# Low-rank path regrouped: one wide c1 matmul over interleaved xfT hi/lo, new t_parts and c2T row layout, split t semaphores

A Trainium2 kernel in raw Bass, reviewed for correctness before it was run.

## The reference

~~~python
import numpy as np
import jax
import jax.numpy as jnp
def _softmax(x, axis=-1):
    return jax.nn.softmax(x, axis=axis)
def _gelu(x):
    return jax.nn.gelu(x, approximate=True)
def _silu(x):
    return jax.nn.silu(x)
def _sigmoid(x):
    return jax.nn.sigmoid(x)
def _layernorm(x, axis=-1, eps=1e-05):
    m = jnp.mean(x, axis=axis, keepdims=True)
    v = jnp.var(x, axis=axis, keepdims=True)
    return (x - m) / jnp.sqrt(v + eps)
def _scatter_add(tgt, idx, src, axis=0):
    return tgt.at[idx].add(src)
def _segment_sum(src, seg, n):
    return jax.ops.segment_sum(src, seg, n)
kernel_name = 'mk_flamingo_gated_d1_seqx_r8_e96fe5'
def setup_inputs(seed: int=0):
    np.random.seed(seed)
    _w = jnp.asarray
    def _rec_inputs():
        import jax
        import jax.numpy as jnp
        _rk = jax.random.key(seed)
        x = -0.0003929 + 0.9999 * jax.random.normal(jax.random.fold_in(_rk, 1), (16, 64, 512), jnp.float32)
        _lenS = 64 - jax.random.randint(jax.random.fold_in(_rk, 7), (16,), 0, max(1, 64 // 4) + 1, jnp.int32)
        _lenS2 = 64 - jax.random.randint(jax.random.fold_in(_rk, 8), (16,), 0, max(1, 64 // 4) + 1, jnp.int32)
        _ctx_1024P = jax.random.normal(jax.random.fold_in(_rk, 11), (16, 16, 128), jnp.float32)
        _ctx_1024c = jax.random.dirichlet(jax.random.fold_in(_rk, 511), 0.3 * jnp.ones((16,), jnp.float32), (16, 64))
        _ctx_1024t = jnp.einsum('bsk,bkd->bsd', _ctx_1024c, _ctx_1024P)
        _ctx_1024t = _ctx_1024t * jax.lax.rsqrt(jnp.mean(jnp.square(_ctx_1024t)) + 1e-12) * 0.953939
        ctx_1024 = -1.39393e-06 + 0.999914 * (_ctx_1024t + 0.3 * jax.random.normal(jax.random.fold_in(_rk, 611), (16, 64, 128), jnp.float32))
        _g = jax.random.normal(jax.random.fold_in(_rk, 9001), (2, 1), jnp.float32)
        _g = jnp.sign(_g) * jnp.maximum(jnp.abs(_g), 1.0) + (_g == 0) * 1.0
        g_xattn = _g[0]
        g_ffn = _g[1]
        return (x, ctx_1024, g_xattn, g_ffn)
    x, ctx_1024, g_xattn, g_ffn = _rec_inputs()
    def _L0_xattn_setup():
        import jax, jax.numpy as jnp
        import numpy as np
        import math
        DIM_V = 64
        key = jax.random.key(seed)
        k1, k2, k3, k4, k5, k6 = jax.random.split(key, 6)
        B, C, N, M = (8, DIM_V, 512, 128)
        pcd_up = jax.random.normal(k1, (B, C, N), dtype=jnp.float32)
        pcd_down = jax.random.normal(k2, (B, C, M), dtype=jnp.float32)
        s = 1.0 / math.sqrt(C)
        Wq = jax.random.normal(k3, (C, C), dtype=jnp.float32) * s
        Wk = jax.random.normal(k4, (C, C), dtype=jnp.float32) * s
        Wv = jax.random.normal(k5, (C, C), dtype=jnp.float32) * s
        Wskip = jax.random.normal(k6, (C, C), dtype=jnp.float32) * s
        return {'pcd_up': pcd_up, 'pcd_down': pcd_down, 'Wq': Wq, 'Wk': Wk, 'Wv': Wv, 'Wskip': Wskip}
    _L0_xattn_all = _L0_xattn_setup()
    _L0_xattn_in = {k: v for k, v in _L0_xattn_all.items() if k in ('Wq', 'Wk', 'Wv', 'Wskip')}
    del _L0_xattn_all
    def _L0_ffn_setup():
        import jax, jax.numpy as jnp
        import numpy as np
        DIM = 512
        INTER = 1792
        SPARSITY = 32
        RANK = 16
        key = jax.random.key(seed)
        ks = jax.random.split(key, 5)
        B, T = (32, 1)
        x = jax.random.normal(ks[0], (B, T, DIM), dtype=jnp.float32)
        c1_w = jax.random.normal(ks[1], (RANK, DIM), dtype=jnp.float32) * (1.0 / np.sqrt(DIM))
        c2_w = jax.random.normal(ks[2], (INTER, RANK), dtype=jnp.float32) * (1.0 / np.sqrt(RANK))
        w1 = jax.random.normal(ks[3], (INTER, DIM), dtype=jnp.float32) * (1.0 / np.sqrt(DIM))
        w2t = jax.random.normal(ks[4], (INTER, DIM), dtype=jnp.float32) * (1.0 / np.sqrt(INTER))
        return {'x': x, 'c1_w': c1_w, 'c2_w': c2_w, 'w1': w1, 'w2t': w2t}
    _L0_ffn_all = _L0_ffn_setup()
    _L0_ffn_in = {k: v for k, v in _L0_ffn_all.items() if k in ('c1_w', 'c2_w', 'w1', 'w2t')}
    del _L0_ffn_all
    return {'x': x, 'ctx_1024': ctx_1024, 'g_xattn': g_xattn, 'g_ffn': g_ffn, 'L0_xattn_Wq': _L0_xattn_in['Wq'], 'L0_xattn_Wk': _L0_xattn_in['Wk'], 'L0_xattn_Wv': _L0_xattn_in['Wv'], 'L0_xattn_Wskip': _L0_xattn_in['Wskip'], 'L0_ffn_c1_w': _L0_ffn_in['c1_w'], 'L0_ffn_c2_w': _L0_ffn_in['c2_w'], 'L0_ffn_w1': _L0_ffn_in['w1'], 'L0_ffn_w2t': _L0_ffn_in['w2t']}
def reference(x, ctx_1024, g_xattn, g_ffn, L0_xattn_Wq, L0_xattn_Wk, L0_xattn_Wv, L0_xattn_Wskip, L0_ffn_c1_w, L0_ffn_c2_w, L0_ffn_w1, L0_ffn_w2t):
    import jax
    import jax.numpy as jnp
    def _L0_xattn_ref(pcd_up, pcd_down, Wq, Wk, Wv, Wskip):
        import jax, jax.numpy as jnp
        import numpy as np
        import math
        DIM_V = 64
        q = jnp.einsum('oc,bcn->bon', Wq, pcd_up)
        k = jnp.einsum('oc,bcm->bom', Wk, pcd_down)
        v = jnp.einsum('oc,bcm->bom', Wv, pcd_down)
        C = q.shape[1]
        scale = jnp.sqrt(jnp.asarray(C, dtype=q.dtype))
        energy = jnp.einsum('bcn,bcm->bnm', q, k) / scale
        attention = jax.nn.softmax(energy, axis=-1)
        x = jnp.einsum('bnm,bcm->bcn', attention, v)
        skip = jnp.einsum('oc,bcn->bon', Wskip, pcd_up)
        return skip + x
    def _L0_ffn_ref(x, c1_w, c2_w, w1, w2t):
        import jax, jax.numpy as jnp
        import numpy as np
        DIM = 512
        INTER = 1792
        SPARSITY = 32
        RANK = 16
        B, T, M = x.shape
        xf = x.reshape(B * T, M)
        inter = xf @ c1_w.T @ c2_w.T
        n_blocks = INTER // SPARSITY
        blk = inter.reshape(B * T, n_blocks, SPARSITY)
        idx = jnp.argmax(blk, axis=-1) + jnp.arange(0, INTER, SPARSITY)
        w1_g = w1[idx]
        w2_g = w2t[idx]
        h = jax.nn.relu(jnp.einsum('bkm,bm->bk', w1_g, xf))
        out = jnp.einsum('bk,bkm->bm', h, w2_g)
        return out.reshape(B, T, M)
    x = x + jnp.tanh(g_xattn[0]) * _L0_xattn_ref(_layernorm(x, axis=-1), ctx_1024, L0_xattn_Wq, L0_xattn_Wk, L0_xattn_Wv, L0_xattn_Wskip)
    x = x + jnp.tanh(g_ffn[0]) * _L0_ffn_ref(_layernorm(x, axis=-1), L0_ffn_c1_w, L0_ffn_c2_w, L0_ffn_w1, L0_ffn_w2t)
    return x
_drawn_inputs = setup_inputs
def setup_inputs(seed=0):
    import zlib
    import numpy as np
    out = dict(_drawn_inputs(seed))
    spreads = {}
    factors = {}
    for name, (base, spread) in spreads.items():
        noise = np.random.default_rng([zlib.crc32(name.encode()), seed]).standard_normal(out[name].shape)
        drawn = base * np.exp(spread * noise) if base else spread * noise
        out[name] = jnp.asarray(drawn.astype(out[name].dtype))
    for name, factor in factors.items():
        out[name] = (out[name] * factor).astype(out[name].dtype)
    return out
~~~

## The kernel before

This version passed the check below.

Parts that the change does not touch are left out, as marked.

~~~python
import concourse.bass as bass
from concourse import mybir
from contextlib import ExitStack
def flamingo_gated_layer(
    nc: bass.Bass,
    x: bass.AP,
    ctx: bass.AP,
    g_xattn: bass.AP,
    g_ffn: bass.AP,
    Wq: bass.AP,
    Wk: bass.AP,
    Wv: bass.AP,
    Wskip: bass.AP,
    c1_w: bass.AP,
    c2_w: bass.AP,
    w1: bass.AP,
    w2t: bass.AP,
    out: bass.AP,
):
    f32 = mybir.dt.float32
    f32r = mybir.dt.float32r
    bf16 = mybir.dt.bfloat16
    ALU = mybir.AluOpType
    ACT = mybir.ActivationFunctionType
    AX = mybir.AxisListType
    P = 128
    B, C, N = x.shape
    M = ctx.shape[2]
    R = c1_w.shape[0]
    F = w1.shape[0]
    BLK = 32
    TILES = B * C // P
    PAIR = P // C
    ND = N // P
    NF = F // P
    GF = 4
    GROUPS = [(g, min(GF, NF - g)) for g in range(0, NF, GF)]
    NG = len(GROUPS)
    GW = GF * P
    EPS = 1e-5
# ... lines 41 to 48 left out
    w2_rows = w2t.rearrange("(k p) n -> p k n", p=P)
    c2_rows = c2_w.rearrange("(k p) r -> p k r", p=P)
    stack = ExitStack()
    with stack:
        def sb(name, shape, dt=f32):
            return stack.enter_context(nc.sbuf_tensor(name, shape, dt))
        def bank(name):
            return stack.enter_context(nc.psum_tensor(name, [P, 512], f32))
        def sem(name):
            return stack.enter_context(nc.semaphore(name))
        w1T_hi = sb("w1T_hi", [P, ND, F], f32r)
        w1T_lo = sb("w1T_lo", [P, ND, F], f32r)
        w2_hi = sb("w2_hi", [P, NF, N], f32r)
        w2_lo = sb("w2_lo", [P, NF, N], f32r)
        c2T = sb("c2T", [P, F], f32r)
        c1T_parts = sb("c1T_parts", [P, ND, 2, P // 2 // R, R], f32r)
        G_hi = sb("G_hi", [P, P], f32r)
        G_lo = sb("G_lo", [P, P], f32r)
        WT_hi = sb("WT_hi", [P, 2, P], f32r)
        WT_lo = sb("WT_lo", [P, 2, P], f32r)
        ident = sb("ident", [P, P])
        doubling = sb("doubling", [P, GW], bf16)
        minus_half = sb("minus_half", [P, 1])
        eps = sb("eps", [P, 1])
        over_n = sb("over_n", [P, 1])
        minus_over_n = sb("minus_over_n", [P, 1])
        gates = sb("gates", [P, 2])
        tanh_g = sb("tanh_g", [P, 2])
        W_in = sb("W_in", [C, 4, C])
        W_bd = sb("W_bd", [P, 4, P])
        c2_raw = sb("c2_raw", [P, NF, R])
        w2_stage = sb("w2_stage", [P, W2_SLOTS, N])
        rows = sb("rows", [P, TILES, N])
# ... lines 82 to 92 left out
        ctx_lo = sb("ctx_lo", [P, M], f32r)
        A_hi = sb("A_hi", [P, PAIR * M], f32r)
        A_lo = sb("A_lo", [P, PAIR * M], f32r)
        v_hi = sb("v_hi", [P, 2 * PAIR, C], f32r)
        v_lo = sb("v_lo", [P, 2 * PAIR, C], f32r)
        neg_max = sb("neg_max", [P, ND * PAIR])
        row_sum = sb("row_sum", [P, ND * PAIR])
        inv_sum = sb("inv_sum", [P, ND * PAIR])
        probs = sb("probs", [P, ND, PAIR, M])
        PT_hi = sb("PT_hi", [P, 2, PAIR, N // 2], f32r)
        PT_lo = sb("PT_lo", [P, 2, PAIR, N // 2], f32r)
        stats2 = sb("stats2", [P, 6])
        mv2 = sb("mv2", [P, 2])
        rstd2 = sb("rstd2", [P, 1])
        xf = sb("xf", [P, N])
        xfT_hi = sb("xfT_hi", [P, ND, P], f32r)
        xfT_lo = sb("xfT_lo", [P, ND, P], f32r)
        t_parts = sb("t_parts", [P, P], f32r)
        blk_max = sb("blk_max", [P, GW // BLK])
        is_max = sb("is_max", [P, GW], bf16)
        first = sb("first", [P, 2, GW], bf16)
        h = sb("h", [P, 2, GW])
        hT_hi = sb("hT_hi", [P, 2, GW], f32r)
        hT_lo = sb("hT_lo", [P, 2, GW], f32r)
        c1_in = xf
        w1_raw = probs[:].rearrange("p j b m -> p (j b m)").rearrange("p (k d f) -> p k d f", k=W1_POOL, d=ND)
        w1_stage = [rows[:, 2 + n, :] for n in range(TILES - 2)] + [h[:, n, :] for n in range(2)]
        c2_parts = w2_hi[:, NF // 2:, :].rearrange("p a b -> p (a b)")[:, 0:NF * P].rearrange("p (k a s r) -> p k a s r", a=P // 2 // R, s=2, r=R)
        inter_ps = [bank("inter0"), bank("inter1")]
        H_ps = [bank("H0"), bank("H1")]
        turn_ps = bank("turn")
        ffn_ps = bank("ffn")
        att_ps = [bank("att0"), bank("att1")]
        w1_banks = [H_ps[0], H_ps[1], turn_ps, H_ps[0], H_ps[1], turn_ps, att_ps[1], ffn_ps, H_ps[1], turn_ps, att_ps[1], ffn_ps, turn_ps, att_ps[1]]
        s_x = [sem("x0_in"), sem("x1_in"), sem("xrest_in")]
        s_KQ = sem("Wk_Wq_in")
        s_VS = sem("Wv_Wskip_in")
        s_c1 = sem("c1_in")
        s_c2 = sem("c2_in")
        s_g = sem("gates_in")
        s_ctx = [sem("ctx0_in"), sem("ctxrest_in")]
        s_w1 = [sem(f"w1_slot{n}_in") for n in range(W1_SLOTS)]
        s_w2 = [sem(f"w2_slot{n}_in") for n in range(W2_SLOTS)]
# ... lines 136 to 186 left out
        PT_hi_ready = sem("PT_hi_ready")
        PT_lo_ready = sem("PT_lo_ready")
        xattn_done = sem("xattn_done")
        x2_ready = sem("x2_ready")
        stats2_ready = sem("stats2_ready")
        mv2_ready = sem("mv2_ready")
        var1_ready = sem("var1_ready")
        var2_ready = sem("var2_ready")
        rstd2_ready = sem("rstd2_ready")
        xf_ready = sem("xf_ready")
        xf_turned = sem("xf_turned")
        xfT_hi_ready = sem("xfT_hi_ready")
        xfT_lo_ready = sem("xfT_lo_ready")
        t_done = sem("t_done")
        t_hi_ready = sem("t_hi_ready")
        t_ready = sem("t_ready")
        inter_done = sem("inter_done")
        blk_max_ready = sem("blk_max_ready")
        is_max_ready = sem("is_max_ready")
        first_ready = sem("first_ready")
        H_done = sem("H_done")
        h_ready = sem("h_ready")
        h_turned = sem("h_turned")
        hT_hi_ready = sem("hT_hi_ready")
        hT_lo_ready = sem("hT_lo_ready")
        ffn_done = sem("ffn_done")
        out_ready = sem("out_ready")
        def wait_past(eng, semaphore, n):
            if not isinstance(n, int) or n > 0:
                eng.wait_ge(semaphore, n)
        CONSTS = 8
        def xf_bank(t):
            return att_ps[0] if isinstance(t, int) and t == 0 else H_ps[0]
        def v_ps(t):
            return ffn_ps[:, 0:M] if isinstance(t, int) and t == 0 else att_ps[0][:, M:2 * M]
        def h_turn_bank(t, g):
            if isinstance(t, int) and t == TILES - 1:
                return [turn_ps, att_ps[0], att_ps[1], turn_ps][g]
            return turn_ps
        def flat(buf):
            return buf[:].rearrange("p a b -> p (a b)")
        def flat2(ap):
            return ap.rearrange("p a b -> p (a b)")
        def chunks(ps):
            return ps[:].rearrange("p (d f) -> p d f", d=ND)
        def at_tile(buf, t):
# ... lines 233 to 240 left out
        def _(sp):
            sp.dma_start(rows[:, 0, :], x_rows[:, 0, :]).then_inc(s_x[0], 16)
            for n, w in enumerate((Wk, Wq, Wv, Wskip)):
                sp.dma_start(W_in[:, n, :], w).then_inc(s_KQ if n < 2 else s_VS, 16)
                if n == 1:
                    sp.dma_start(ctx_all[:, 0, :], ctx_rows[:, 0, :]).then_inc(s_ctx[0], 16)
            sp.dma_start(c2_raw[:], c2_rows).then_inc(s_c2, 16)
            sp.wait_ge(c1_zeroed, 1)
            sp.dma_start(c1_in[0:R, :], c1_w).then_inc(s_c1, 16)
            def load_w1(k0, k1):
                for k in range(k0, k1):
                    slot = k % W1_SLOTS
                    if k >= W1_SLOTS:
                        sp.wait_ge(w1_turned, k - W1_SLOTS + 1)
                    sp.dma_start(w1_stage[slot], w1_rows[:, k, :]).then_inc(s_w1[slot], 16)
            def load_w2(k0, k1):
                for k in range(k0, k1):
                    slot = k % W2_SLOTS
# ... lines 259 to 261 left out
            load_w1(0, 1)
            sp.dma_start(gates[:, 0:1], g_xattn.unsqueeze(0).to_broadcast([P, 1])).then_inc(s_g, 16)
            sp.dma_start(gates[:, 1:2], g_ffn.unsqueeze(0).to_broadcast([P, 1])).then_inc(s_g, 16)
            load_w1(1, 4)
            load_w2(0, 3)
# ... lines 267 to 274 left out
            load_w2(8, NF)
            sp.wait_ge(w1_turned, NF)
            sp.dma_start(rows[:, 2:, :], x_rows[:, 2:, :]).then_inc(s_x[2], 16)
            with sp.Fori(0, TILES) as t:
# ... lines 279 to 282 left out
        def _(pool):
            nc.gpsimd.memset(ident[:], 0.0).then_inc(zeroed, 1)
            nc.gpsimd.memset(minus_half[:], -0.5).then_inc(consts_ready, 1)
            nc.gpsimd.memset(eps[:], EPS).then_inc(consts_ready, 1)
            nc.gpsimd.memset(over_n[:], 1.0 / N).then_inc(consts_ready, 1)
            nc.gpsimd.memset(minus_over_n[:], -1.0 / N).then_inc(consts_ready, 1)
            for buf in (A_hi[:], A_lo[:], v_hi[:], v_lo[:]):
                nc.gpsimd.memset(buf.bitcast(f32), 0.0).then_inc(consts_ready, 1)
            pool.wait_ge(zeroed, 1)
            nc.gpsimd.affine_select(out=ident[:], in_=ident[:], compare_op=ALU.not_equal, fill=1.0, base=0,
                                    pattern=[[-1, P]], channel_multiplier=1).then_inc(ident_ready, 1)
            def mean1(t):
                pool.wait_ge(x_sum_ready, t)
                nc.gpsimd.tensor_tensor(neg_mean[:], x_sum[:], minus_over_n[:], ALU.mult).then_inc(neg_mean_ready, 1)
            def rstd1_step(t):
                pool.wait_ge(square_sum_ready, t)
                nc.gpsimd.tensor_tensor(var_eps[:], square_sum[:], over_n[:], ALU.mult).then_inc(var1_ready, 1)
                pool.wait_ge(var1_ready, t * 2 - 1)
                nc.gpsimd.tensor_tensor(var_eps[:], var_eps[:], eps[:], ALU.add).then_inc(var1_ready, 1)
                pool.wait_ge(var1_ready, t * 2)
                nc.gpsimd.tensor_tensor(rstd1[:], var_eps[:], minus_half[:], ALU.pow).then_inc(rstd1_ready, 1)
            def ctx_low(t):
                pool.wait_ge(ctx_hi_ready, t + 1)
                nc.gpsimd.tensor_tensor(ctx_lo[:], at_tile(ctx_all, t), ctx_hi[:].bitcast(f32), ALU.subtract).then_inc(ctx_lo_ready, 1)
            def rstd2_step(t):
                pool.wait_ge(mv2_ready, t + 1)
                nc.gpsimd.tensor_tensor(rstd2[:], mv2[:, 1:2], eps[:], ALU.add).then_inc(var2_ready, 1)
                pool.wait_ge(var2_ready, t + 1)
                nc.gpsimd.tensor_tensor(rstd2[:], rstd2[:], minus_half[:], ALU.pow).then_inc(rstd2_ready, 1)
            def up_low(t):
                pool.wait_ge(up_hi_ready, t + 1)
                nc.gpsimd.tensor_tensor(up_lo[:], up[:], up_hi[:].bitcast(f32), ALU.subtract).then_inc(up_lo_ready, 1)
            def normalise(t):
                for half in range(2):
# ... lines 317 to 319 left out
                    pr = probs[:, js, :, :].rearrange("p j b m -> p (j b) m")
                    nc.gpsimd.tensor_tensor(pr, pr, inv_sum[:, cols].unsqueeze(2).to_broadcast([P, ND * PAIR // 2, M]),
                                            ALU.mult).then_inc(probs_ready, 1)
            def w2_low(k0, k1):
                for k in range(k0, k1):
                    if k < W2_POOL:
                        pool.wait_ge(s_w2[k], 16)
                        nc.gpsimd.tensor_copy(w2_hi[:, k, :], w2_stage[:, k, :]).then_inc(w2_pool_hi_ready, 1)
                        pool.wait_ge(w2_pool_hi_ready, k + 1)
                    else:
                        pool.wait_ge(w2_hi_ready, k - W2_POOL + 1)
                    nc.gpsimd.tensor_tensor(w2_lo[:, k, :], w2_stage[:, k % W2_SLOTS, :], w2_hi[:, k, :].bitcast(f32),
                                            ALU.subtract).then_inc(w2_lo_ready, 1)
            pool.wait_ge(consts_ready, CONSTS)
            pool.wait_ge(x0_mv_ready, 1)
            nc.gpsimd.tensor_tensor(var_eps[:], mv2[:, 1:2], eps[:], ALU.add).then_inc(x0_var_ready, 1)
            pool.wait_ge(x0_var_ready, 1)
            nc.gpsimd.tensor_tensor(rstd1[:], var_eps[:], minus_half[:], ALU.pow).then_inc(rstd1_ready, 1)
            ctx_low(0)
            pool.wait_ge(s_c2, 16)
            nc.gpsimd.tensor_copy(c2_parts[:, :, :, 0, :], c2_raw[:].unsqueeze(2).to_broadcast([P, NF, P // 2 // R, R])
                                  ).then_inc(c2_parts_ready, 1)
            pool.wait_ge(c2_parts_ready, 1)
            nc.gpsimd.tensor_tensor(c2_parts[:, :, :, 1, :], c2_raw[:].unsqueeze(2).to_broadcast([P, NF, P // 2 // R, R]),
                                    c2_parts[:, :, :, 0, :].bitcast(f32), ALU.subtract).then_inc(c2_parts_ready, 1)
            w2_low(0, 2)
            rstd2_step(0)
            w2_low(2, W2_POOL)
            def body(t):
                first_tile = isinstance(t, int)
                ctx_low(t + 1)
                mean1(t + 1)
                if first_tile:
                    w2_low(3, 4)
                rstd1_step(t + 1)
                if first_tile:
                    up_low(t + 1)
                    for n in range(W1_POOL):
                        pool.wait_ge(w1_raw_ready, n + 1)
                        ks = slice((NF - W1_POOL + n) * P, (NF - W1_POOL + n + 1) * P)
                        nc.gpsimd.tensor_tensor(w1T_lo[:, :, ks], w1_raw[:, n, :, :], w1T_hi[:, :, ks].bitcast(f32), ALU.subtract
                                                ).then_inc(w1_pool_lo_ready, 1)
                    w2_low(4, 6)
# ... lines 363 to 374 left out
        def _(act):
            def mean(t):
                nc.scalar.activation(centred[:], at_tile(rows, t), ACT.Copy, accum_out=x_sum[:]).then_inc(x_sum_ready, 1)
                ctx_high(t)
            def centre(t):
# ... lines 380 to 383 left out
            def norm1(t):
                act.wait_ge(rstd1_ready, t + 1)
                nc.scalar.activation(up[:], centred[:], ACT.Copy, scale=rstd1[:]).then_inc(up_ready, 1)
                act.wait_ge(up_ready, t + 1)
                nc.scalar.activation(up_hi[:], up[:], ACT.Copy).then_inc(up_hi_ready, 1)
            def ctx_high(t):
                if isinstance(t, int):
                    act.wait_ge(s_ctx[min(t, 1)], 16)
                nc.scalar.activation(ctx_hi[:], at_tile(ctx_all, t), ACT.Copy).then_inc(ctx_hi_ready, 1)
            def A_high():
                for b in range(PAIR):
# ... lines 395 to 397 left out
            def v_high(t):
                nc.scalar.activation(v_hi[:, 0:2 * PAIR:PAIR + 1, :], v_ps(t).rearrange("p (b c) -> p b c", b=PAIR),
                                     ACT.Copy).then_inc(AV_hi_ready, 1)
            def AV_high(t):
                act.wait_ge(AV_done, t + 1)
# ... lines 403 to 409 left out
                            j = half * ND // 2 + jj
                            col = j * PAIR + b
                            at = (jj * PAIR + b) * M
                            last = nc.scalar.activation(probs[:, j, b, :], att_ps[half][:, at:at + M], ACT.Exp,
                                                        bias=neg_max[:, col:col + 1],
                                                        accum_out=row_sum[:, col:col + 1])
                    last.then_inc(exp_ready, 1)
            def PT_high_half(t, half):
                act.wait_ge(probs_turned, t * 2 + half + 1)
                nc.scalar.activation(flat2(PT_hi[:, half, :, :]), att_ps[half][:], ACT.Copy).then_inc(PT_hi_ready, 1)
            def PT_high(t):
                PT_high_half(t, 0)
                PT_high_half(t, 1)
            def xfT_high(t):
                act.wait_ge(xf_turned, t + 1)
                nc.scalar.activation(flat(xfT_hi), xf_bank(t)[:], ACT.Copy).then_inc(xfT_hi_ready, 1)
            def t_high(t):
                act.wait_ge(t_done, t + 1)
                nc.scalar.activation(t_parts[:], inter_ps[0][:, 0:P], ACT.Copy).then_inc(t_hi_ready, 1)
            def hT_high(t, g):
                w = GROUPS[g][1] * P
                act.wait_ge(h_turned, t * NG + g + 1)
                nc.scalar.activation(hT_hi[:, g % 2, 0:w], h_turn_bank(t, g)[:, 0:w], ACT.Relu).then_inc(hT_hi_ready, 1)
            def w1_high(k0, k1):
                for k in range(k0, k1):
                    act.wait_ge(w1_turned, k + 1)
                    nc.scalar.activation(w1T_hi[:, :, k * P:(k + 1) * P], chunks(w1_banks[k]), ACT.Copy).then_inc(w1_hi_ready, 1)
            def w1_high_raw(k):
                w1_high(k, k + 1)
                nc.scalar.activation(w1_raw[:, k - NF + W1_POOL, :, :], chunks(w1_banks[k]), ACT.Copy).then_inc(w1_raw_ready, 1)
            def w2_high(k0, k1):
                for k in range(k0, k1):
                    slot = k % W2_SLOTS
                    act.wait_ge(s_w2[slot], 16 * (k // W2_SLOTS + 1))
                    nc.scalar.activation(w2_hi[:, k, :], w2_stage[:, slot, :], ACT.Copy).then_inc(w2_hi_ready, 1)
            act.wait_ge(consts_ready, 2)
            nc.scalar.activation(tanh_g[:, 0:1], eps[:], ACT.Tanh).then_inc(tanh_ready, 1)
            ctx_high(0)
            act.wait_ge(wprod_ready, 1)
            nc.scalar.activation(G_hi[:], H_ps[0][:, 0:P], ACT.Copy, scale=float(C) ** -0.5).then_inc(whi_ready, 1)
            act.wait_ge(up_ready, 1)
            nc.scalar.activation(up_hi[:], up[:], ACT.Copy).then_inc(up_hi_ready, 1)
            act.wait_ge(consts_ready, CONSTS)
            act.wait_ge(A0_done, 1)
            A_high().then_inc(A0_hi_ready, 1)
            act.wait_ge(wprod_ready, 2)
            nc.scalar.activation(flat(WT_hi), H_ps[1][:, 0:2 * P], ACT.Copy).then_inc(whi_ready, 1)
            def c2_copy(g):
                k0, n = GROUPS[g]
                act.wait_ge(c2_turned, g + 1)
                nc.scalar.activation(c2T[:, k0 * P:(k0 + n) * P], inter_ps[g % 2][:, 0:n * P], ACT.Copy).then_inc(c2_ready, 1)
            w1_high(0, 1)
            act.wait_ge(s_g, 16 * 2)
            act.wait_ge(tanh_ready, 1)
            nc.scalar.activation(tanh_g[:], gates[:], ACT.Tanh).then_inc(tanh_ready, 1)
            exps(0)
            act.wait_ge(AV_done, 1)
            v_high(0)
            PT_high_half(0, 0)
            act.wait_ge(c1_turned, 1)
            nc.scalar.activation(c1T_parts[:, :, 0, :, :], c1_turned_rep, ACT.Copy).then_inc(c1_hi_ready, 1)
            w1_high(1, 2)
            PT_high_half(0, 1)
            w1_high(2, 8)
            c2_copy(0)
            c2_copy(1)
            xfT_high(0)
            c2_copy(2)
            c2_copy(3)
            w1_high(8, 9)
            act.wait_ge(s_x[1], 16)
            mean(1)
            w2_high(3, 4)
            w1_high(9, 10)
            t_high(0)
            w1_high(10, NF - W1_POOL)
            centre(1)
            w1_high_raw(NF - 2)
            def body(t):
                first_tile = isinstance(t, int)
# ... lines 490 to 524 left out
        def _(dve):
# ... lines 526 to 534 left out
            def v_low(t):
                nc.vector.tensor_tensor(v_lo[:, 0:2 * PAIR:PAIR + 1, :], v_ps(t).rearrange("p (b c) -> p b c", b=PAIR),
                                        v_hi[:, 0:2 * PAIR:PAIR + 1, :].bitcast(f32), ALU.subtract).then_inc(AV_lo_ready, 1)
            def AV_low(t):
                dve.wait_ge(AV_hi_ready, t + 1)
# ... lines 540 to 552 left out
            def PT_low_half(t, half):
                dve.wait_ge(PT_hi_ready, t * 2 + half + 1)
                nc.vector.tensor_tensor(flat2(PT_lo[:, half, :, :]), att_ps[half][:], flat2(PT_hi[:, half, :, :]).bitcast(f32),
                                        ALU.subtract).then_inc(PT_lo_ready, 1)
            def PT_low(t):
                PT_low_half(t, 0)
                PT_low_half(t, 1)
            def x2_step(t):
                dve.wait_ge(xattn_done, t + 1)
                nc.vector.scalar_tensor_tensor(at_tile(rows, t), att_ps[0][:], tanh_g[:, 0:1], at_tile(rows, t),
                                               ALU.mult, ALU.add).then_inc(x2_ready, 1)
                dve.wait_ge(consts2_ready, 2)
                dve.wait_ge(x2_ready, t + 1)
                nc.vector.bn_stats(stats2[:], at_tile(rows, t)).then_inc(stats2_ready, 1)
                dve.wait_ge(consts2_ready, 2)
                dve.wait_ge(stats2_ready, t + 1)
                nc.vector.bn_aggr(mv2[:], stats2[:]).then_inc(mv2_ready, 1)
            def xf_step(t):
                dve.wait_ge(rstd2_ready, t + 1)
                nc.vector.tensor_scalar(xf[:], at_tile(rows, t), mv2[:, 0:1], rstd2[:], ALU.subtract, ALU.mult).then_inc(xf_ready, 1)
            def xfT_low(t):
                dve.wait_ge(xfT_hi_ready, t + 1)
                nc.vector.tensor_tensor(flat(xfT_lo), xf_bank(t)[:], flat(xfT_hi).bitcast(f32), ALU.subtract).then_inc(xfT_lo_ready, 1)
            def t_low(t):
                dve.wait_ge(t_hi_ready, t + 1)
                for rs in (slice(P // 4, P // 2), slice(3 * P // 4, P)):
                    last = nc.vector.tensor_tensor(t_parts[rs, :], inter_ps[0][rs, 0:P], t_parts[rs, :].bitcast(f32), ALU.subtract)
                last.then_inc(t_ready, 1)
            def w1_low(k0, k1):
                for k in range(k0, k1):
                    ks = slice(k * P, (k + 1) * P)
                    dve.wait_ge(w1_hi_ready, k + 1)
                    nc.vector.tensor_tensor(w1T_lo[:, :, ks], chunks(w1_banks[k]), w1T_hi[:, :, ks].bitcast(f32), ALU.subtract
                                            ).then_inc(w1_lo_ready, 1)
            def choose(t, g):
                find_max(t, g)
                scan(t, g)
            def find_max(t, g):
                w = GROUPS[g][1] * P
                n = t * NG + g
                dve.wait_ge(inter_done, n + 1)
                blocks = inter_ps[g % 2][:, 0:w].rearrange("p (b i) -> p b i", i=BLK)
                nc.vector.tensor_reduce(blk_max[:, 0:w // BLK], blocks, AX.X, ALU.max).then_inc(blk_max_ready, 1)
                dve.wait_ge(blk_max_ready, n + 1)
                nc.vector.tensor_tensor(is_max[:, 0:w].rearrange("p (b i) -> p b i", i=BLK), blocks,
                                        blk_max[:, 0:w // BLK].unsqueeze(2).to_broadcast([P, w // BLK, BLK]),
                                        ALU.is_equal).then_inc(is_max_ready, 1)
            def scan(t, g):
# ... lines 601 to 612 left out
            def hT_low(t, g):
                w = GROUPS[g][1] * P
                dve.wait_ge(hT_hi_ready, t * NG + g + 1)
                nc.vector.scalar_tensor_tensor(hT_lo[:, g % 2, 0:w], h_turn_bank(t, g)[:, 0:w], 0.0, hT_hi[:, g % 2, 0:w].bitcast(f32),
                                               ALU.max, ALU.subtract).then_inc(hT_lo_ready, 1)
            def result(t):
                dve.wait_ge(ffn_done, t + 1)
# ... lines 620 to 633 left out
            dve.wait_ge(rstd1_ready, 1)
            nc.vector.tensor_scalar(up[:], rows[:, 0, :], mv2[:, 0:1], rstd1[:], ALU.subtract, ALU.mult).then_inc(up_ready, 1)
            dve.wait_ge(whi_ready, 1)
            nc.vector.scalar_tensor_tensor(G_lo[:], H_ps[0][:, 0:P], float(C) ** -0.5, G_hi[:].bitcast(f32),
                                           ALU.mult, ALU.subtract).then_inc(wlo_ready, 1)
            dve.wait_ge(s_VS, 16 * 2)
            W_copy(2)
            dve.wait_ge(up_ready, 1)
            dve.wait_ge(up_hi_ready, 1)
            nc.vector.tensor_tensor(up_lo[:], up[:], up_hi[:].bitcast(f32), ALU.subtract).then_inc(up_lo_ready, 1)
            dve.wait_ge(consts_ready, CONSTS)
            dve.wait_ge(A0_hi_ready, 1)
            A_low().then_inc(A0_lo_ready, 1)
            dve.wait_ge(whi_ready, 2)
            nc.vector.tensor_tensor(flat(WT_lo), H_ps[1][:, 0:2 * P], flat(WT_hi).bitcast(f32), ALU.subtract).then_inc(wlo_ready, 1)
            w1_low(0, 1)
            row_max(0, 0)
            row_max(0, 1)
            for half in range(2):
                inv_sums(0, half)
                js = slice(half * ND // 2, (half + 1) * ND // 2)
                cols = slice(half * ND * PAIR // 2, (half + 1) * ND * PAIR // 2)
                pr = probs[:, js, :, :].rearrange("p j b m -> p (j b) m")
                dve.wait_ge(inv_sum_ready, half + 1)
                nc.vector.tensor_tensor(pr, pr, inv_sum[:, cols].unsqueeze(2).to_broadcast([P, ND * PAIR // 2, M]),
                                        ALU.mult).then_inc(probs_ready, 1)
            dve.wait_ge(AV_hi_ready, 1)
            v_low(0)
            PT_low_half(0, 0)
            w1_low(1, 2)
            PT_low_half(0, 1)
            dve.wait_ge(c1_hi_ready, 1)
            nc.vector.tensor_tensor(c1T_parts[:, :, 1, :, :], c1_turned_rep, c1T_parts[:, :, 0, :, :].bitcast(f32),
                                    ALU.subtract).then_inc(c1_lo_ready, 1)
            w1_low(2, 3)
            dve.wait_ge(tanh_ready, 2)
            x2_step(0)
            w1_low(3, 4)
            xf_step(0)
            w1_low(4, 5)
            xfT_low(0)
            w1_low(5, 10)
            t_low(0)
            w1_low(10, NF - W1_POOL)
            def body(t):
                first_tile = isinstance(t, int)
                choose(t, 0)
                if not first_tile:
# ... lines 682 to 744 left out
        def _(pe):
# ... lines 746 to 774 left out
            def xattn(t):
                pe.wait_ge(PT_lo_ready, t * 2 + 1)
                three_passes(att_ps[0][:], WT_hi[:, 1, :], WT_lo[:, 1, :], up_hi[:], up_lo[:], True, False)
                if isinstance(t, int) and t == 0:
                    pe.wait_ge(AV_lo_ready, 1)
                pe.wait_ge(PT_hi_ready, t * 2 + 2)
                for b in range(PAIR):
                    vs = slice(PAIR * b, PAIR * (b + 1))
                    nc.tensor.matmul(att_ps[0][:], flat2(v_hi[:, vs, :]), PT_hi[:, :, b, :], start=False, stop=False)
                    nc.tensor.matmul(att_ps[0][:], flat2(v_lo[:, vs, :]), PT_hi[:, :, b, :], start=False, stop=False)
                pe.wait_ge(PT_lo_ready, t * 2 + 2)
                for b in range(PAIR):
                    vs = slice(PAIR * b, PAIR * (b + 1))
                    last = nc.tensor.matmul(att_ps[0][:], flat2(v_hi[:, vs, :]), PT_lo[:, :, b, :], start=False, stop=b == PAIR - 1)
                last.then_inc(xattn_done, 1)
            def turn_xf(t):
                pe.wait_ge(xf_ready, t + 1)
                for d in range(ND):
                    last = nc.tensor.transpose(xf_bank(t)[:, d * P:(d + 1) * P], xf[:, d * P:(d + 1) * P], ident[:])
                last.then_inc(xf_turned, 1)
            def low_rank(t):
                for part, (xfT, xfT_ready) in enumerate(((xfT_hi, xfT_hi_ready), (xfT_lo, xfT_lo_ready))):
                    pe.wait_ge(xfT_ready, t + 1)
                    for d in range(ND):
                        c1 = c1T_parts[:, d, :, :, :].rearrange("p a b r -> p (a b r)")
                        last = nc.tensor.matmul(inter_ps[0][:, 0:P], c1, xfT[:, d, :], start=part == 0 and d == 0,
                                                stop=part == 1 and d == ND - 1)
                last.then_inc(t_done, 1)
            def inter(t, g):
                k0, n = GROUPS[g]
                if g == 0:
                    pe.wait_ge(t_ready, t + 1)
                if g >= 2:
                    pe.wait_ge(is_max_ready, t * NG + g - 1)
                nc.tensor.matmul(inter_ps[g % 2][:, 0:n * P], t_parts[:], c2T[:, k0 * P:(k0 + n) * P],
                                 start=True, stop=True).then_inc(inter_done, 1)
            def H(t, g, part=None):
                k0, n = GROUPS[g]
                fs = slice(k0 * P, (k0 + n) * P)
                ps = H_ps[g % 2][:, 0:n * P]
                if g >= 2:
                    pe.wait_ge(h_ready, t * NG + g - 1)
                if part != 1:
                    for d in range(ND):
                        nc.tensor.matmul(ps, xfT_hi[:, d, :], w1T_hi[:, d, fs], start=d == 0, stop=False)
                        nc.tensor.matmul(ps, xfT_hi[:, d, :], w1T_lo[:, d, fs], start=False, stop=False)
                if part != 0:
                    for d in range(ND):
                        last = nc.tensor.matmul(ps, xfT_lo[:, d, :], w1T_hi[:, d, fs], start=False, stop=d == ND - 1)
                    last.then_inc(H_done, 1)
            def turn_h(t, g):
# ... lines 826 to 831 left out
                last.then_inc(h_turned, 1)
            def down(t, g, part=None):
                k0, n = GROUPS[g]
                ks = range(n) if part is None else range(part * n // 2, (part + 1) * n // 2)
                if ks[0] == 0:
                    pe.wait_ge(hT_lo_ready, t * NG + g + 1)
                    pe.wait_ge(w2_lo_ready, k0 + n)
                for k in ks:
                    fs = slice(k * P, (k + 1) * P)
                    last = three_passes(ffn_ps[:], hT_hi[:, g % 2, fs], hT_lo[:, g % 2, fs], w2_hi[:, k0 + k, :], w2_lo[:, k0 + k, :],
                                        k0 + k == 0, k0 + k == NF - 1)
                if k0 + ks[-1] == NF - 1:
                    last.then_inc(ffn_done, 1)
            def turn_w1(k0, k1):
                for k in range(k0, k1):
                    slot = k % W1_SLOTS
# ... lines 848 to 855 left out
            pe.wait_ge(W_bd_ready, 1)
            nc.tensor.matmul(H_ps[0][:, 0:P], W_bd[:, 0, :], W_bd[:, 1, :], start=True, stop=True).then_inc(wprod_ready, 1)
            pe.wait_ge(ctx_lo_ready, 1)
            pe.wait_ge(wlo_ready, 1)
            A().then_inc(A0_done, 1)
            pe.wait_ge(W_bd_ready, 2)
            for n in range(2):
                last = nc.tensor.transpose(H_ps[1][:, n * P:(n + 1) * P], W_bd[:, 2 + n, :], ident[:])
            last.then_inc(wprod_ready, 1)
            turn_w1(0, 1)
            energy(0)
            pe.wait_ge(wlo_ready, 2)
            v(0)
            def turn_c1():
                pe.wait_ge(s_c1, 16)
                for d in range(ND):
                    last = nc.tensor.matmul(inter_ps[0][:, d * R:(d + 1) * R], c1_in[:, d * P:(d + 1) * P], ident[:, 0:R], start=True, stop=True)
                last.then_inc(c1_turned, 1)
            def turn_c2(g):
                k0, n = GROUPS[g]
                if g == 0:
                    pe.wait_ge(c2_parts_ready, 2)
                    pe.wait_ge(c1_lo_ready, 1)
                if g >= 2:
                    pe.wait_ge(c2_ready, g - 1)
                for k in range(n):
                    last = nc.tensor.transpose(inter_ps[g % 2][:, k * P:(k + 1) * P],
                                               c2_parts[:, k0 + k, :, :, :].rearrange("p a s r -> p (a s r)").bitcast(f32), ident[:])
                last.then_inc(c2_turned, 1)
            turn_w1(1, 2)
            turn_c1()
            turn_w1(2, 4)
            turn_probs(0)
            xattn(0)
            turn_w1(4, 8)
            turn_c2(0)
            turn_c2(1)
            turn_xf(0)
            turn_c2(2)
            turn_c2(3)
            turn_w1(8, 9)
            pe.wait_ge(w1_lo_ready, 4)
            pe.wait_ge(xfT_hi_ready, 1)
            H(0, 0, 0)
            turn_w1(9, 10)
# ... lines 901 to 905 left out
            def body(t):
# ... lines 907 to 918 left out
                if first_tile:
                    pe.wait_ge(w1_lo_ready, NF - W1_POOL)
                    pe.wait_ge(w1_raw_ready, 1)
                turn_h(t, 0)
# ... lines 923 to 969 left out
_INS = ['x', 'ctx_1024', 'g_xattn', 'g_ffn', 'L0_xattn_Wq', 'L0_xattn_Wk', 'L0_xattn_Wv', 'L0_xattn_Wskip',
        'L0_ffn_c1_w', 'L0_ffn_c2_w', 'L0_ffn_w1', 'L0_ffn_w2t']
def kernel(**inputs):
# ... lines 973 to 977 left out
    for name in _INS:
        a = np.ascontiguousarray(inputs[name])
        arrays[f"in_{name}"] = a
        args.append(nc.dram_tensor(f"in_{name}", a.shape, mybir.dt.from_np(a.dtype), kind="ExternalInput").ap())
    x = arrays["in_x"]
    args.append(nc.dram_tensor("out", x.shape, mybir.dt.from_np(x.dtype), kind="ExternalOutput").ap())
# ... lines 984 to 987 left out
~~~

## The change

The low-rank stage that feeds the block argmax multiplied c1 by the high and low halves of the normalised rows in two passes of 128 columns. The change stores the two halves side by side in one `xfT` buffer, so each of the four contraction chunks is a single matmul of 256 columns. The 128 rows of `t_parts` and `c2T` are rearranged so that one matmul still sums every product that matters. Evacuation of the result is split so that VectorE works on one 32-partition strip while ScalarE copies the last strip, with `t_lo_ready` and `t_rest_ready` replacing `t_ready`.

~~~diff
--- before.py
+++ after.py
@@ -60,9 +60,9 @@
         w1T_lo = sb("w1T_lo", [P, ND, F], f32r)
         w2_hi = sb("w2_hi", [P, NF, N], f32r)
         w2_lo = sb("w2_lo", [P, NF, N], f32r)
         c2T = sb("c2T", [P, F], f32r)
-        c1T_parts = sb("c1T_parts", [P, ND, 2, P // 2 // R, R], f32r)
+        c1T_parts = sb("c1T_parts", [P, ND, P // 2 // R, 2, R], f32r)
         G_hi = sb("G_hi", [P, P], f32r)
         G_lo = sb("G_lo", [P, P], f32r)
         WT_hi = sb("WT_hi", [P, 2, P], f32r)
         WT_lo = sb("WT_lo", [P, 2, P], f32r)
@@ -104,10 +104,10 @@
         stats2 = sb("stats2", [P, 6])
         mv2 = sb("mv2", [P, 2])
         rstd2 = sb("rstd2", [P, 1])
         xf = sb("xf", [P, N])
-        xfT_hi = sb("xfT_hi", [P, ND, P], f32r)
-        xfT_lo = sb("xfT_lo", [P, ND, P], f32r)
+        xfT = sb("xfT", [P, ND, 2, P], f32r)
+        xfT_hi, xfT_lo = xfT[:, :, 0, :], xfT[:, :, 1, :]
         t_parts = sb("t_parts", [P, P], f32r)
         blk_max = sb("blk_max", [P, GW // BLK])
         is_max = sb("is_max", [P, GW], bf16)
         first = sb("first", [P, 2, GW], bf16)
@@ -116,9 +116,9 @@
         hT_lo = sb("hT_lo", [P, 2, GW], f32r)
         c1_in = xf
         w1_raw = probs[:].rearrange("p j b m -> p (j b m)").rearrange("p (k d f) -> p k d f", k=W1_POOL, d=ND)
         w1_stage = [rows[:, 2 + n, :] for n in range(TILES - 2)] + [h[:, n, :] for n in range(2)]
-        c2_parts = w2_hi[:, NF // 2:, :].rearrange("p a b -> p (a b)")[:, 0:NF * P].rearrange("p (k a s r) -> p k a s r", a=P // 2 // R, s=2, r=R)
+        c2_parts = w2_hi[:, NF // 2:, :].rearrange("p a b -> p (a b)")[:, 0:NF * P].rearrange("p (k a r) -> p k a r", a=P // R, r=R)
         inter_ps = [bank("inter0"), bank("inter1")]
         H_ps = [bank("H0"), bank("H1")]
         turn_ps = bank("turn")
         ffn_ps = bank("ffn")
@@ -198,9 +198,10 @@
         xfT_hi_ready = sem("xfT_hi_ready")
         xfT_lo_ready = sem("xfT_lo_ready")
         t_done = sem("t_done")
         t_hi_ready = sem("t_hi_ready")
-        t_ready = sem("t_ready")
+        t_lo_ready = sem("t_lo_ready")
+        t_rest_ready = sem("t_rest_ready")
         inter_done = sem("inter_done")
         blk_max_ready = sem("blk_max_ready")
         is_max_ready = sem("is_max_ready")
         first_ready = sem("first_ready")
@@ -336,13 +337,13 @@
             pool.wait_ge(x0_var_ready, 1)
             nc.gpsimd.tensor_tensor(rstd1[:], var_eps[:], minus_half[:], ALU.pow).then_inc(rstd1_ready, 1)
             ctx_low(0)
             pool.wait_ge(s_c2, 16)
-            nc.gpsimd.tensor_copy(c2_parts[:, :, :, 0, :], c2_raw[:].unsqueeze(2).to_broadcast([P, NF, P // 2 // R, R])
+            nc.gpsimd.tensor_copy(c2_parts[:, :, 2:, :], c2_raw[:].unsqueeze(2).to_broadcast([P, NF, P // R - 2, R])
                                   ).then_inc(c2_parts_ready, 1)
             pool.wait_ge(c2_parts_ready, 1)
-            nc.gpsimd.tensor_tensor(c2_parts[:, :, :, 1, :], c2_raw[:].unsqueeze(2).to_broadcast([P, NF, P // 2 // R, R]),
-                                    c2_parts[:, :, :, 0, :].bitcast(f32), ALU.subtract).then_inc(c2_parts_ready, 1)
+            nc.gpsimd.tensor_tensor(c2_parts[:, :, 0:2, :], c2_raw[:].unsqueeze(2).to_broadcast([P, NF, 2, R]),
+                                    c2_parts[:, :, 2:4, :].bitcast(f32), ALU.subtract).then_inc(c2_parts_ready, 1)
             w2_low(0, 2)
             rstd2_step(0)
             w2_low(2, W2_POOL)
             def body(t):
@@ -421,12 +422,13 @@
                 PT_high_half(t, 0)
                 PT_high_half(t, 1)
             def xfT_high(t):
                 act.wait_ge(xf_turned, t + 1)
-                nc.scalar.activation(flat(xfT_hi), xf_bank(t)[:], ACT.Copy).then_inc(xfT_hi_ready, 1)
+                nc.scalar.activation(xfT_hi, chunks(xf_bank(t)), ACT.Copy).then_inc(xfT_hi_ready, 1)
             def t_high(t):
                 act.wait_ge(t_done, t + 1)
-                nc.scalar.activation(t_parts[:], inter_ps[0][:, 0:P], ACT.Copy).then_inc(t_hi_ready, 1)
+                nc.scalar.activation(t_parts[0:3 * P // 4, :], inter_ps[0][0:3 * P // 4, 0:P], ACT.Copy).then_inc(t_hi_ready, 1)
+                nc.scalar.activation(t_parts[3 * P // 4:, :], inter_ps[0][3 * P // 4:, P:2 * P], ACT.Copy).then_inc(t_rest_ready, 1)
             def hT_high(t, g):
                 w = GROUPS[g][1] * P
                 act.wait_ge(h_turned, t * NG + g + 1)
                 nc.scalar.activation(hT_hi[:, g % 2, 0:w], h_turn_bank(t, g)[:, 0:w], ACT.Relu).then_inc(hT_hi_ready, 1)
@@ -466,9 +468,9 @@
             act.wait_ge(AV_done, 1)
             v_high(0)
             PT_high_half(0, 0)
             act.wait_ge(c1_turned, 1)
-            nc.scalar.activation(c1T_parts[:, :, 0, :, :], c1_turned_rep, ACT.Copy).then_inc(c1_hi_ready, 1)
+            nc.scalar.activation(c1T_parts[:, :, :, 0, :], c1_turned_rep, ACT.Copy).then_inc(c1_hi_ready, 1)
             w1_high(1, 2)
             PT_high_half(0, 1)
             w1_high(2, 8)
             c2_copy(0)
@@ -571,14 +573,14 @@
                 dve.wait_ge(rstd2_ready, t + 1)
                 nc.vector.tensor_scalar(xf[:], at_tile(rows, t), mv2[:, 0:1], rstd2[:], ALU.subtract, ALU.mult).then_inc(xf_ready, 1)
             def xfT_low(t):
                 dve.wait_ge(xfT_hi_ready, t + 1)
-                nc.vector.tensor_tensor(flat(xfT_lo), xf_bank(t)[:], flat(xfT_hi).bitcast(f32), ALU.subtract).then_inc(xfT_lo_ready, 1)
+                nc.vector.tensor_tensor(xfT_lo, chunks(xf_bank(t)), xfT_hi.bitcast(f32), ALU.subtract).then_inc(xfT_lo_ready, 1)
             def t_low(t):
                 dve.wait_ge(t_hi_ready, t + 1)
-                for rs in (slice(P // 4, P // 2), slice(3 * P // 4, P)):
-                    last = nc.vector.tensor_tensor(t_parts[rs, :], inter_ps[0][rs, 0:P], t_parts[rs, :].bitcast(f32), ALU.subtract)
-                last.then_inc(t_ready, 1)
+                rs = slice(P // 2, 3 * P // 4)
+                nc.vector.tensor_tensor(t_parts[rs, :], inter_ps[0][rs, 0:P], t_parts[rs, :].bitcast(f32), ALU.subtract
+                                        ).then_inc(t_lo_ready, 1)
             def w1_low(k0, k1):
                 for k in range(k0, k1):
                     ks = slice(k * P, (k + 1) * P)
                     dve.wait_ge(w1_hi_ready, k + 1)
@@ -662,9 +664,9 @@
             PT_low_half(0, 0)
             w1_low(1, 2)
             PT_low_half(0, 1)
             dve.wait_ge(c1_hi_ready, 1)
-            nc.vector.tensor_tensor(c1T_parts[:, :, 1, :, :], c1_turned_rep, c1T_parts[:, :, 0, :, :].bitcast(f32),
+            nc.vector.tensor_tensor(c1T_parts[:, :, :, 1, :], c1_turned_rep, c1T_parts[:, :, :, 0, :].bitcast(f32),
                                     ALU.subtract).then_inc(c1_lo_ready, 1)
             w1_low(2, 3)
             dve.wait_ge(tanh_ready, 2)
             x2_step(0)
@@ -792,19 +794,18 @@
                 for d in range(ND):
                     last = nc.tensor.transpose(xf_bank(t)[:, d * P:(d + 1) * P], xf[:, d * P:(d + 1) * P], ident[:])
                 last.then_inc(xf_turned, 1)
             def low_rank(t):
-                for part, (xfT, xfT_ready) in enumerate(((xfT_hi, xfT_hi_ready), (xfT_lo, xfT_lo_ready))):
-                    pe.wait_ge(xfT_ready, t + 1)
-                    for d in range(ND):
-                        c1 = c1T_parts[:, d, :, :, :].rearrange("p a b r -> p (a b r)")
-                        last = nc.tensor.matmul(inter_ps[0][:, 0:P], c1, xfT[:, d, :], start=part == 0 and d == 0,
-                                                stop=part == 1 and d == ND - 1)
+                pe.wait_ge(xfT_lo_ready, t + 1)
+                for d in range(ND):
+                    last = nc.tensor.matmul(inter_ps[0][:, 0:2 * P], c1T_parts[:, d, :, :, :].rearrange("p a s r -> p (a s r)"),
+                                            flat2(xfT[:, d, :, :]), start=d == 0, stop=d == ND - 1)
                 last.then_inc(t_done, 1)
             def inter(t, g):
                 k0, n = GROUPS[g]
                 if g == 0:
-                    pe.wait_ge(t_ready, t + 1)
+                    pe.wait_ge(t_lo_ready, t + 1)
+                    pe.wait_ge(t_rest_ready, t + 1)
                 if g >= 2:
                     pe.wait_ge(is_max_ready, t * NG + g - 1)
                 nc.tensor.matmul(inter_ps[g % 2][:, 0:n * P], t_parts[:], c2T[:, k0 * P:(k0 + n) * P],
                                  start=True, stop=True).then_inc(inter_done, 1)
@@ -879,9 +880,9 @@
                 if g >= 2:
                     pe.wait_ge(c2_ready, g - 1)
                 for k in range(n):
                     last = nc.tensor.transpose(inter_ps[g % 2][:, k * P:(k + 1) * P],
-                                               c2_parts[:, k0 + k, :, :, :].rearrange("p a s r -> p (a s r)").bitcast(f32), ident[:])
+                                               flat2(c2_parts[:, k0 + k, :, :]).bitcast(f32), ident[:])
                 last.then_inc(c2_turned, 1)
             turn_w1(1, 2)
             turn_c1()
             turn_w1(2, 4)
~~~

## The check

The check is the build for the chip, then a run in the instruction-level simulator with its race detector on. The run must end, and the outputs must be finite and agree with the reference within bounds. The ways it can end:

A. it passes
B. a data race: two accesses to the same memory (SBUF, PSUM or DRAM) that nothing orders, a PSUM bank conflict among them
C. a semaphore race: a wait that different increments can meet, or an increment or clear that is not ordered with a wait and can change what the wait sees
D. deadlock or hang: instructions wait on each other for ever, whether the build finds the cycle, the simulator stops, or the run times out
E. NaN or inf turns up in an output or on the way
F. wrong values: finite, but they differ from the reference by more than the check allows
G. a read of memory that was never written or still holds another tile's data, or an access out of bounds
H. the build refuses the kernel: no space, an operand or instruction that the hardware rules do not allow, or a check of the builder such as low-precision accumulation
I. the chip stops the program with an error

## The review, before the run

**Algebra of the new layout.** `c1T_parts` is now (a, s, r), so the stationary columns run c1_hi, c1_lo in blocks of 16, four times over. `flat2(xfT[:, d, :, :])` is xf_hi in columns 0–127 and xf_lo in 128–255.
- Call A = c1_hi·xf_hi, B = c1_lo·xf_hi, C = c1_hi·xf_lo and D = c1_lo·xf_lo.
- `t_parts` rows 0–31 and 32–63 hold rounded A, B. Rows 64–95 become their residuals in `t_low`. Rows 96–127 take C, D from columns `P:2 * P`.
- `c2_parts` blocks 0–1 are c2_lo and blocks 2–7 are c2_hi.
- The sum is (A+B)hi·c2_lo + (A+B)hi·c2_hi + (A+B)lo·c2_hi + (C+D)·c2_hi. Every first-order term appears exactly once.

**Numerics.** What is lost is lo·lo, (C+D)·c2_lo and the rounding of C. These are second order, like the term `three_passes` drops. There are 1024 × 56 argmaxes. An error near 5e-7 gives roughly 0.1 expected flips, comparable with ordinary fp32 rounding.

**Shapes.**
- `c2_parts`: 14·8·16 = 1792 = NF·P, the same bytes as before. Copy `2:` plus subtract `0:2` writes all eight blocks, and the source `2:4` is covered by `pool.wait_ge(c2_parts_ready, 1)`. There are still two increments for `wait_ge(c2_parts_ready, 2)`.
- `c1T_parts[:, :, :, s, :]` is [P, 4, 4, 16], the same shape as the old slice against `c1_turned_rep`.
- `xfT_hi` and `chunks(xf_bank(t))` are both [P, 4, 128]. `xfT_hi[:, d, :]` in `H` is still 128 contiguous elements.
- The matmul output is 256 fp32 columns, 1 KiB, inside one bank. `start=d==0` opens one group and nothing else writes that bank inside it.
- SBUF total is unchanged, and there is one semaphore more.

**Dropped wait on `xfT_hi_ready` in `low_rank`.** DVE waits on it before the subtract that raises `xfT_lo_ready`, so PE sees both halves transitively. `down` relies on the same pattern with `hT_lo_ready`. `H(0, 0, 0)` keeps its own `pe.wait_ge(xfT_hi_ready, 1)`.

**Interleaving hi and lo.** `H(0, 0, 0)` may read `xfT_hi` while DVE writes `xfT_lo`. The bytes are disjoint. The earlier version already had ACT writing `w1T_hi[:, :, ks]` for later ks while PE read other ks, so a strided neighbour is not taken as overlap.

**Reuse of `t_parts` and `inter_ps[0]`.**
- `t_high` waits `t_done`, which follows the previous tile's `inter` matmuls in PE order. Its second activation sits behind the same wait.
- `inter(t, 0)` overwrites the bank only after both `t_lo_ready` and `t_rest_ready` reach t+1. Each rises once per tile. `t_lo_ready` also implies the first activation finished, so all three reads are closed.
- `low_rank` now writes columns 128–255 too. Earlier readers of that bank (`c2_copy(2)`, and `find_max` on group 2) each read all 512 columns in one instruction, so whatever ordered columns 0–127 orders these.

**Deadlock.** PE already waited for `xfT_lo_ready` before raising `t_done`. Waiting sooner adds no cycle, because `xfT_low` needs nothing that PE issues after the earlier `turn_xf`.

**Uninitialised reads.** Rows 0–95 and 96–127 of `t_parts` are all written, and PSUM `[96:, P:2P]` is written by the same matmul group.

**Least trusted place.** In `t_high` the second activation reads `inter_ps[0][3 * P // 4:, P:2 * P]` after `t_hi_ready` has released DVE, which reads `inter_ps[0][64:96, 0:P]`. Nothing orders these two engines in one PSUM bank. The Trainium skill's PSUM page puts collisions per bank and 32-partition quadrant, and says different quadrants of one bank run clean. Here the quadrants are 2 and 3, and the ACT write to `t_parts[96:]` is disjoint from the DVE write to `t_parts[64:96]`. It would fail only under a checker that goes by whole bank.

Remaining small doubt: a use of `t_ready` in code not shown would stop the build, but its only visible uses were replaced.

Chances: A 82%, B 9%, C 1%, D 1%, E 0.5%, F 3%, G 1%, H 2%, I 0.5%.

Forecast: A.

## The result

The version passed the check.

## Which parts matter

Each of these was run through the same check:

- the change without its part at lines 340 to 428 (from `nc.gpsimd.tensor_copy(c2_parts[:, :, :, 0, :], c2_raw[:].unsqueeze(2).`) of the kernel before: was refused by the build ("IndexError: too many indices for AP: access pattern is 4-dimensional, but 5 were indexed /   line 984, in kernel: flamingo_gated_layer(nc, *args) /   line 283, in flamingo_gated_layer: @block.gpsimd")
- the change without its part at lines 666 to 801 (from `nc.vector.tensor_tensor(c1T_parts[:, :, 1, :, :], c1_turned_rep, c1T_p`) of the kernel before: was refused by the build ("AssertionError: tensor_tensor free size mismatch: AP[0] has 128 elements per partition, AP[1] has 256 elements per partition /   line 987, in kernel: flamingo_gated_layer(nc, *args) /   line 526, in flamingo_gated_layer: @block.vector")

## Why

**The wide matmul.** `flat2(xfT[:, d, :, :])` puts the high half in columns 0–127 and the low half in columns 128–255. The stationary columns run (a, s, r), with four copies of 16 c1_hi and 16 c1_lo columns. Write A = c1_hi·xf_hi, B = c1_lo·xf_hi, C = c1_hi·xf_lo and D = c1_lo·xf_lo.
- Rows 0–95 of `t_parts` come from columns 0–127, so they hold A and B.
- Rows 96–127 come from `P:2 * P`, so they hold C and D.
- `t_low` turns rows 64–95 into residuals.

**The match with `c2_parts`.** Blocks 0–1 of 16 rows are c2_lo and blocks 2–7 are c2_hi. Rows 0–31 multiply rounded A, B by c2_lo, rows 32–63 multiply them by c2_hi, rows 64–95 multiply the residuals by c2_hi, and rows 96–127 multiply C, D by c2_hi. No first-order product is missing or counted twice. Leaving blocks 0–1 as c2_hi would count rounded A, B twice and drop the c2_lo product. `inter` feeds only the block argmax, which a factor of two does not move, so the output would change only where the wrong low-order terms flip a near tie (not run).

**Both halves before PE reads.** `low_rank` waits only on `pe.wait_ge(xfT_lo_ready, t + 1)`. DVE raises it after `dve.wait_ge(xfT_hi_ready, t + 1)`, so the high half is complete as well. Waiting on `xfT_hi_ready` alone would remove the wait that names the low half; whether a wait in the lines left out would still order it is not shown (not run).

**Two writers of `t_parts`.** ACT writes rows 0–95, then rows 96–127. DVE rewrites rows 64–95 after `t_hi_ready`, which follows the first activation. `inter(t, 0)` waits on `t_lo_ready` and `t_rest_ready`, one increment each per tile. Those two waits cover every row, and they also close all three reads of `inter_ps[0]` before the matmul overwrites it. With `t_lo_ready` alone, the wait that names the second activation would be gone; whether a wait in the lines left out would still order it against PE is not shown (not run).

**One bank, two engines.** The second activation and the DVE subtract both read `inter_ps[0]` with no order between them. DVE is on partitions 64–95 and ACT on 96–127, which are different quadrants. They also write disjoint partitions of `t_parts`. The pass shows that the check accepts this. It does not show whether the two overlapped in time, nor whether the detector judges two reads at all.

**What the shortened runs show.** Both were refused by the build.
- Without the part at lines 340 to 428, the GpSimd code indexes a 4-D `c2_parts` with five indices.
- Without the part at lines 666 to 801, `c1T_parts[:, :, 1, :, :]` selects one of the four copies, 4·2·16 = 128 elements, against 256 in `c1_turned_rep`. That 256 is 4·4·16, so the new slice `[:, :, :, 1, :]` fits.

These runs show that the new shapes of `c2_parts` and `c1T_parts` and the code that indexes them must change together. They say nothing about the new waits or the numerics, because neither reached the simulator.

**Not settled.** How near the outputs came to the bounds is not shown, so the cost of the dropped second-order terms is known only to be acceptable for the inputs of the check. The order between `low_rank` and earlier readers of `inter_ps[0]` lies partly in lines left out. The change widens the write from 128 to 256 columns, and the visible `c2_copy` and `find_max` for group 2 read all 512 columns, so the pass is consistent with that order holding.

## On a chip

The unordered ACT and DVE reads in `inter_ps[0]` sit in quadrants 3 and 2, and the Trainium skill's PSUM page reports that accesses to different quadrants of one bank run clean on trn2. Nothing shown tells whether f32r rounding on the chip equals the simulator's, so the argmax choices near ties remain open there.

## The review in hindsight

The forecast was right. A sound step was to treat the unordered ACT and DVE reads of `inter_ps[0]` as the main suspicion and to close it by partition numbers: "Here the quadrants are 2 and 3". The row-by-row match of `t_parts` against the `c2_parts` blocks settled in the same concrete way which products are summed, and the transitive wait through `xfT_lo_ready` closed the dropped one.

One weak step is the numeric estimate. "An error near 5e-7 gives roughly 0.1 expected flips" starts from an error size that is not derived from any f32r rounding rule or from the gaps between block maxima. The pass is compatible with it but does not confirm it. The firmer ground was the list of dropped terms, which are all second order, like the term `three_passes` drops. The earlier low-rank path kept them, since its rows paired the rounded t and its residual with both c2_hi and c2_lo, so its pass does not vouch for dropping them here.

## What to carry to other kernels

When a split-precision product is regrouped into fewer matmuls, write out which rows and columns hold each partial product and check that each first-order term meets its partner exactly once. When one ready semaphore becomes two, check that the consumer waits on both and that together they cover every writer of the operand and every reader of the bank about to be overwritten. For two engines left unordered in one PSUM bank, work out the 32-partition quadrants: the skill reports different quadrants clean and the same quadrant an error, even for two reads.
